# A change to a kernel

A Trainium2 kernel in raw Bass. Each change is traced through the code before it is run; then its result is given, and at the end why.

## The reference

~~~python
import numpy as np
import jax
import jax.numpy as jnp
def _softmax(x, axis=-1):
    return jax.nn.softmax(x, axis=axis)
def _gelu(x):
    return jax.nn.gelu(x, approximate=True)
def _silu(x):
    return jax.nn.silu(x)
def _sigmoid(x):
    return jax.nn.sigmoid(x)
def _layernorm(x, axis=-1, eps=1e-05):
    m = jnp.mean(x, axis=axis, keepdims=True)
    v = jnp.var(x, axis=axis, keepdims=True)
    return (x - m) / jnp.sqrt(v + eps)
def _scatter_add(tgt, idx, src, axis=0):
    return tgt.at[idx].add(src)
def _segment_sum(src, seg, n):
    return jax.ops.segment_sum(src, seg, n)
kernel_name = 'mk_adj_resnorm_d1_adj_r2_75c012'
def setup_inputs(seed: int=0):
    np.random.seed(seed)
    _w = jnp.asarray
    def _rec_inputs():
        import jax
        import jax.numpy as jnp
        _gk = jax.random.key(seed)
        x = 0.0002279 + 0.9999 * jax.random.normal(jax.random.fold_in(_gk, 1), (8192, 128), jnp.float32)
        _a = jax.random.bernoulli(jax.random.fold_in(_gk, 2), 0.000488281, (8192, 8192))
        adj = _a.astype(jnp.int32)
        return (x, adj)
    x, adj = _rec_inputs()
    def _L0_gnn_setup():
        import jax, jax.numpy as jnp
        import numpy as np
        N = 4096
        IN_F = 128
        OUT_F = 128
        ALPHA = 0.2
        NEG_FILL = -9000000000000000.0
        key = jax.random.key(seed)
        k_adj, k_h, k_w, k_a = jax.random.split(key, 4)
        adj = jax.random.randint(k_adj, (N, N), 0, 2, dtype=jnp.int32)
        h = jax.random.normal(k_h, (N, IN_F), dtype=jnp.float32)
        W = jax.random.normal(k_w, (IN_F, OUT_F), dtype=jnp.float32) * (2.0 / (IN_F + OUT_F)) ** 0.5
        a = jax.random.normal(k_a, (2 * OUT_F, 1), dtype=jnp.float32) * (2.0 / (2 * OUT_F + 1)) ** 0.5
        return {'adj': adj, 'h': h, 'W': W, 'a': a}
    _L0_gnn_all = _L0_gnn_setup()
    _L0_gnn_in = {k: v for k, v in _L0_gnn_all.items() if k in ('W', 'a')}
    del _L0_gnn_all
    return {'x': x, 'adj': adj, 'L0_gnn_W': _L0_gnn_in['W'], 'L0_gnn_a': _L0_gnn_in['a']}
def reference(x, adj, L0_gnn_W, L0_gnn_a):
    import jax
    import jax.numpy as jnp
    def _L0_gnn_ref(adj, h, W, a):
        import jax, jax.numpy as jnp
        import numpy as np
        N = 4096
        IN_F = 128
        OUT_F = 128
        ALPHA = 0.2
        NEG_FILL = -9000000000000000.0
        Wh = h @ W
        Wh1 = Wh @ a[:OUT_F, :]
        Wh2 = Wh @ a[OUT_F:, :]
        e = jax.nn.leaky_relu(Wh1 + Wh2.T, ALPHA)
        attention = jnp.where(adj > 0, e, jnp.float32(NEG_FILL))
        attention = jax.nn.softmax(attention, axis=1)
        h_prime = attention @ Wh
        return jax.nn.elu(h_prime)
    x = _layernorm(x + _L0_gnn_ref(adj, x, L0_gnn_W, L0_gnn_a), axis=-1)
    return x
_drawn_inputs = setup_inputs
def setup_inputs(seed=0):
    import zlib
    import numpy as np
    out = dict(_drawn_inputs(seed))
    spreads = {}
    factors = {}
    for name, (base, spread) in spreads.items():
        noise = np.random.default_rng([zlib.crc32(name.encode()), seed]).standard_normal(out[name].shape)
        drawn = base * np.exp(spread * noise) if base else spread * noise
        out[name] = jnp.asarray(drawn.astype(out[name].dtype))
    for name, factor in factors.items():
        out[name] = (out[name] * factor).astype(out[name].dtype)
    return out
~~~

## The kernel

This version passes the check below.

~~~python
from contextlib import ExitStack
import concourse.bass as bass
from concourse import mybir
ALU = mybir.AluOpType
ACT = mybir.ActivationFunctionType
AX = mybir.AxisListType
F32 = mybir.dt.float32
BF16 = mybir.dt.bfloat16
I32 = mybir.dt.int32
RMAX = bass.bass_isa.ReduceOp.max
P = 128
ALPHA = 0.2
EPS = 1e-05
def gat_norm(nc, adj_t, x_t, x, w, w_t, a_t, out):
    N, F = x.shape
    JT = N // P
    IT = 4
    GW = IT * P
    G = N // GW
    CJ = adj_t.shape[2] // GW
    C = JT // CJ
    R = 4
    SW = C // R
    FV = F + 1
    BANK = 512
    HALF = 2
    with ExitStack() as ctx:
        def sb(name, shape, dt=F32):
            return ctx.enter_context(nc.sbuf_tensor(name, shape, dt))
        def sem(name):
            return ctx.enter_context(nc.semaphore(name))
        adj_ring = sb("adj_ring", [P, R, CJ, GW], I32)
        edge_ring = sb("edge_ring", [P, R, CJ, GW], BF16)
        wgt_ring = sb("wgt_ring", [P, R, CJ, GW])
        gamma = sb("gamma", [P, G, GW])
        vals = sb("vals", [P, JT, FV])
        beta = sb("beta", [P, JT])
        w_ext = sb("w_ext", [P, FV])
        w_tr = sb("w_tr", [P, F])
        a_sb = sb("a_sb", [P, 2])
        a_cols = sb("a_cols", [P, FV])
        wa1 = sb("wa1", [P, P])
        tmax_p = sb("tmax_p", [P, 1])
        tmax = sb("tmax", [P, 1])
        neg8 = sb("neg8", [P, 1])
        neg2 = sb("neg2", [P, 1])
        eps_sb = sb("eps_sb", [P, 1])
        xsum4 = sb("xsum4", [P, R])
        xsum = sb("xsum", [P, 1])
        xmean = sb("xmean", [P, P])
        wh_mean = sb("wh_mean", [P, 1, F])
        x_in = sb("x_in", [P, IT, F])
        lone = sb("lone", [P, IT, 1])
        den = sb("den", [P, IT, 1])
        rden = sb("rden", [P, IT, 1])
        agg = sb("agg", [P, IT, F])
        unif = sb("unif", [P, IT, F])
        neg = sb("neg", [P, IT, F])
        expd = sb("expd", [P, IT, F])
        res = sb("res", [P, IT, F])
        stats = sb("stats", [P, IT, 6])
        mdif = sb("mdif", [P, IT, 1])
        msum = sb("msum", [P, IT, 1])
        vsum = sb("vsum", [P, IT, 1])
        mean = sb("mean", [P, IT, 1])
        sdev = sb("sdev", [P, IT, 1])
        rstd = sb("rstd", [P, IT, 1])
        y_out = sb("y_out", [P, IT, F])
        psum = ctx.enter_context(nc.psum_tensor("psum", [P, 8, BANK], F32))
        xt_flat = wgt_ring[:, :, :, :].rearrange("p r q i -> p (r q i)")
        s_small = sem("s_small")
        s_xt = [sem(f"s_xt{r}") for r in range(R)]
        s_adj = [sem(f"s_adj{r}") for r in range(R)]
        s_eps = sem("s_eps")
        s_acols = sem("s_acols")
        s_wa = sem("s_wa")
        s_wasb = sem("s_wasb")
        s_wh = sem("s_wh")
        s_wh_dve = sem("s_wh_dve")
        s_wh_act = sem("s_wh_act")
        s_s = sem("s_s")
        s_sclip = sem("s_sclip")
        s_gamma = sem("s_gamma")
        s_tp = sem("s_tp")
        s_tmax = sem("s_tmax")
        s_neg = sem("s_neg")
        s_beta = sem("s_beta")
        s_vals = sem("s_vals")
        s_xs = sem("s_xs")
        s_xsum = sem("s_xsum")
        s_mean = sem("s_mean")
        s_meansb = sem("s_meansb")
        s_edge = sem("s_edge")
        s_wgt = sem("s_wgt")
        s_used = sem("s_used")
        s_bank = sem("s_bank")
        s_epi = sem("s_epi")
        s_neg_h = sem("s_neg_h")
        s_exp = sem("s_exp")
        s_var = sem("s_var")
        s_sd = sem("s_sd")
        s_rstd = sem("s_rstd")
        s_xin = sem("s_xin")
        s_xused = sem("s_xused")
        s_y = sem("s_y")
        s_out = sem("s_out")
        s_yfree = sem("s_yfree")
        x_rows = x.rearrange("(g t p) f -> g p t f", t=IT, p=P)
        out_rows = out.rearrange("(g t p) f -> g p t f", t=IT, p=P)
        block = ctx.enter_context(nc.Block())
        @block.sync
        def _(sp):
            sp.dma_start(w_ext[:, 0:F], w).then_inc(s_small, 16)
            sp.dma_start(w_tr[:, :], w_t).then_inc(s_small, 16)
            sp.dma_start(a_sb[:, :], a_t).then_inc(s_small, 16)
            for r in range(R):
                sp.dma_start(xt_flat[:, r * CJ * GW:(r + 1) * CJ * GW],
                             x_t[:, r * CJ * GW:(r + 1) * CJ * GW]).then_inc(s_xt[r], 16)
            for r in range(R):
                sp.dma_start(adj_ring[:, r].rearrange("p q i -> p (q i)"), adj_t[r]).then_inc(s_adj[r], 16)
            with sp.Fori(1, G * SW) as k:
                for r in range(R):
                    sp.wait_ge(s_edge, k * R + (r + 1 - R))
                    sp.dma_start(adj_ring[:, r].rearrange("p q i -> p (q i)"),
                                 adj_t[bass.ds(k * R + r, 1)].rearrange("o p n -> (o p) n")).then_inc(s_adj[r], 16)
        @block.gpsimd
        def _(pool):
            pool.sem_inc(s_yfree, 1)
            pool.wait_ge(s_tp, 1)
            nc.gpsimd.partition_all_reduce(tmax[:, :], tmax_p[:, :], P, RMAX).then_inc(s_tmax, 1)
            pool.dma_start(x_in[:, :, :], x_rows[0]).then_inc(s_xin, 16)
            with pool.Fori(0, G - 1) as g:
                pool.wait_ge(s_xused, g + 1)
                pool.dma_start(x_in[:, :, :], x_rows[bass.ds(g + 1, 1)].rearrange("o p t f -> (o p) t f")
                               ).then_inc(s_xin, 16)
                pool.wait_ge(s_y, g + 1)
                pool.dma_start(out_rows[bass.ds(g, 1)].rearrange("o p t f -> (o p) t f"), y_out[:, :, :]
                               ).then_inc(s_out, 16)
                pool.wait_ge(s_out, g * 16 + 16)
                pool.sem_inc(s_yfree, 1)
            pool.wait_ge(s_y, G)
            pool.dma_start(out_rows[G - 1], y_out[:, :, :]).then_inc(s_out, 16)
            pool.wait_ge(s_out, 16 * G)
        @block.scalar
        def _(act):
            for r in range(R):
                act.wait_ge(s_xt[r], 16)
                nc.scalar.activation(edge_ring[:, r].rearrange("p q i -> p (q i)"),
                                     xt_flat[:, r * CJ * GW:(r + 1) * CJ * GW], ACT.Copy,
                                     accum_out=xsum4[:, r:r + 1]).then_inc(s_xs, 1)
                for b in range(4 * r + 1, 4 * r + 4, 2):
                    act.wait_ge(s_wh, b + 1)
                    nc.scalar.copy(vals[:, 4 * b:4 * b + 4, :].rearrange("p (k h) f -> p k (h f)", h=HALF),
                                   psum[:, 2:4, 0:HALF * FV]).then_inc(s_wh_act, 1)
            act.wait_ge(s_neg, 2)
            nc.scalar.activation(beta[:, :], vals[:, :, F], ACT.Exp, bias=neg8[:, :],
                                 scale=1 - ALPHA).then_inc(s_beta, 1)
            act.wait_ge(s_beta, 1)
            nc.scalar.activation(vals[:, :, F], vals[:, :, F], ACT.Exp, bias=neg2[:, :],
                                 scale=ALPHA).then_inc(s_beta, 1)
            for g in range(G):
                act.wait_ge(s_sclip, g + 1)
                nc.scalar.activation(gamma[:, g, :], gamma[:, g, :], ACT.Exp,
                                     scale=-(1 - ALPHA)).then_inc(s_gamma, 1)
            def edges(k):
                for r in range(R):
                    act.wait_ge(s_adj[r], k * 16 + 16)
                    if not (isinstance(k, int) and k == 0):
                        act.wait_ge(s_wgt, k * R + (r + 1 - R))
                    nc.scalar.activation(edge_ring[:, r].rearrange("p q i -> p (q i)"),
                                         adj_ring[:, r].rearrange("p q i -> p (q i)"), ACT.Relu).then_inc(s_edge, 1)
            def epilogue(g):
                act.wait_ge(s_neg_h, g + 1)
                nc.scalar.activation(expd[:, :, :], neg[:, :, :], ACT.Exp).then_inc(s_exp, 1)
                act.wait_ge(s_var, g + 1)
                nc.scalar.activation(sdev[:, :, :], vsum[:, :, :], ACT.Sqrt, bias=eps_sb[:, :], scale=1.0 / F).then_inc(s_sd, 1)
            edges(0)
            with act.Fori(1, SW) as k:
                edges(k)
            with act.Fori(0, G - 1) as g:
                edges((g + 1) * SW)
                epilogue(g)
                with act.Fori(1, SW) as k:
                    edges((g + 1) * SW + k)
            epilogue(G - 1)
        @block.vector
        def _(dve):
            nc.vector.memset(eps_sb[:, :], EPS).then_inc(s_eps, 1)
            dve.wait_ge(s_small, 48)
            nc.vector.tensor_copy(a_cols[:, 0:P], a_sb[:, 0:1].to_broadcast([P, P])).then_inc(s_acols, 1)
            nc.vector.tensor_copy(a_cols[:, P:FV], a_sb[:, 1:2]).then_inc(s_acols, 1)
            dve.wait_ge(s_wa, 1)
            nc.vector.tensor_copy(wa1[:, :], psum[:, 4, 0:P]).then_inc(s_wasb, 1)
            nc.vector.tensor_copy(w_ext[:, F:FV], psum[:, 4, P:FV]).then_inc(s_wasb, 1)
            for b in range(0, JT // 4, 2):
                dve.wait_ge(s_wh, b + 1)
                nc.vector.tensor_copy(vals[:, 4 * b:4 * b + 4, :].rearrange("p (k h) f -> p k (h f)", h=HALF),
                                      psum[:, 0:2, 0:HALF * FV]).then_inc(s_wh_dve, 1)
            dve.wait_ge(s_wh_dve, JT // 8)
            dve.wait_ge(s_wh_act, JT // 8)
            nc.vector.tensor_reduce(tmax_p[:, :], vals[:, :, F], AX.X, ALU.max).then_inc(s_tp, 1)
            dve.wait_ge(s_xs, R)
            nc.vector.tensor_reduce(xsum[:, :], xsum4[:, :], AX.X, ALU.add).then_inc(s_xsum, 1)
            dve.wait_ge(s_xsum, 1)
            nc.vector.tensor_scalar(xmean[:, :], xsum[:, 0:1].to_broadcast([P, P]), 1.0 / N, None,
                                    ALU.mult).then_inc(s_xsum, 1)
            dve.wait_ge(s_tmax, 1)
            nc.vector.tensor_scalar(neg8[:, :], tmax[:, :], -(1 - ALPHA), None, ALU.mult).then_inc(s_neg, 1)
            nc.vector.tensor_scalar(neg2[:, :], tmax[:, :], -ALPHA, None, ALU.mult).then_inc(s_neg, 1)
            for g in range(G):
                dve.wait_ge(s_s, g + 1)
                nc.vector.tensor_scalar(gamma[:, g, :], psum[:, 4 + g % 4, :], tmax[:, 0:1], 0.0,
                                        ALU.add, ALU.max).then_inc(s_sclip, 1)
            dve.wait_ge(s_beta, 2)
            nc.vector.tensor_tensor(vals[:, :, 0:F], vals[:, :, 0:F],
                                    vals[:, :, F:FV].to_broadcast([P, JT, F]), ALU.mult).then_inc(s_vals, 1)
            dve.wait_ge(s_mean, 1)
            nc.vector.tensor_copy(wh_mean[:, 0, :], psum[:, 0, 0:F]).then_inc(s_bank, 2)
            dve.wait_ge(s_gamma, G)
            def weights(g, sweep):
                for r in range(R):
                    c = g * C + sweep * R + r
                    dve.wait_ge(s_edge, c + 1)
                    dve.wait_ge(s_used, c + 1)
                    for q in range(CJ):
                        jt = sweep * R * CJ + r * CJ + q
                        gam = gamma[:, g, :] if isinstance(g, int) else \
                            gamma[:, bass.ds(g, 1), :].rearrange("p o i -> p (o i)")
                        bet = beta[:, jt:jt + 1] if isinstance(jt, int) else beta[:, bass.ds(jt, 1)]
                        op = nc.vector.scalar_tensor_tensor(
                            out=wgt_ring[:, r, q, :], in0=gam, scalar=bet, in1=edge_ring[:, r, q, :],
                            op0=ALU.max, op1=ALU.min)
                    op.then_inc(s_wgt, 1)
            STEPS = 13
            def epilogue(g, par):
                b0 = 4 * par
                num = psum[:, b0:b0 + IT, 0:F]
                dps = psum[:, b0:b0 + IT, F:FV]
                e0 = g * STEPS
                dve.wait_ge(s_used, (g + 1) * C + R)
                nc.vector.tensor_scalar(lone[:, :, :], dps, 0.0, None, ALU.is_equal).then_inc(s_epi, 1)
                dve.wait_ge(s_epi, e0 + 1)
                nc.vector.tensor_tensor(den[:, :, :], dps, lone[:, :, :], ALU.add).then_inc(s_epi, 1)
                dve.wait_ge(s_epi, e0 + 2)
                nc.vector.reciprocal(rden[:, :, :], den[:, :, :]).then_inc(s_epi, 1)
                dve.wait_ge(s_epi, e0 + 3)
                nc.vector.tensor_tensor(agg[:, :, :], num, rden[:, :, :].to_broadcast([P, IT, F]),
                                        ALU.mult).then_inc(s_bank, 1)
                nc.vector.tensor_tensor(unif[:, :, :], wh_mean[:, :, :].to_broadcast([P, IT, F]),
                                        lone[:, :, :].to_broadcast([P, IT, F]), ALU.mult).then_inc(s_epi, 1)
                dve.wait_ge(s_epi, e0 + 4)
                dve.wait_ge(s_bank, g + 3)
                nc.vector.tensor_tensor(agg[:, :, :], agg[:, :, :], unif[:, :, :], ALU.add).then_inc(s_epi, 1)
                dve.wait_ge(s_epi, e0 + 5)
                nc.vector.tensor_scalar(neg[:, :, :], agg[:, :, :], 0.0, None, ALU.min).then_inc(s_neg_h, 1)
                dve.wait_ge(s_xin, g * 16 + 16)
                nc.vector.tensor_scalar(agg[:, :, :], agg[:, :, :], 0.0, -1.0, ALU.max, ALU.add).then_inc(s_epi, 1)
                dve.wait_ge(s_epi, e0 + 6)
                nc.vector.tensor_tensor(agg[:, :, :], agg[:, :, :], x_in[:, :, :], ALU.add).then_inc(s_xused, 1)
                dve.wait_ge(s_xused, g + 1)
                dve.wait_ge(s_exp, g + 1)
                nc.vector.tensor_tensor(res[:, :, :], agg[:, :, :], expd[:, :, :], ALU.add).then_inc(s_epi, 1)
                dve.wait_ge(s_epi, e0 + 7)
                for t in range(IT):
                    op = nc.vector.bn_stats(stats[:, t, :], res[:, t, :])
                op.then_inc(s_epi, 1)
                dve.wait_ge(s_epi, e0 + 8)
                nc.vector.tensor_tensor(mdif[:, :, :], stats[:, :, 1:2], stats[:, :, 4:5], ALU.subtract).then_inc(s_epi, 1)
                nc.vector.tensor_tensor(msum[:, :, :], stats[:, :, 1:2], stats[:, :, 4:5], ALU.add).then_inc(s_epi, 1)
                nc.vector.tensor_tensor(vsum[:, :, :], stats[:, :, 2:3], stats[:, :, 5:6], ALU.add).then_inc(s_epi, 1)
                dve.wait_ge(s_epi, e0 + 11)
                nc.vector.scalar_tensor_tensor(out=mdif[:, :, :], in0=mdif[:, :, :], scalar=F / 4, in1=mdif[:, :, :],
                                               op0=ALU.mult, op1=ALU.mult).then_inc(s_epi, 1)
                nc.vector.tensor_scalar(mean[:, :, :], msum[:, :, :], 0.5, None, ALU.mult).then_inc(s_epi, 1)
                dve.wait_ge(s_epi, e0 + 13)
                nc.vector.tensor_tensor(vsum[:, :, :], vsum[:, :, :], mdif[:, :, :], ALU.add).then_inc(s_var, 1)
                dve.wait_ge(s_sd, g + 1)
                nc.vector.reciprocal(rstd[:, :, :], sdev[:, :, :]).then_inc(s_rstd, 1)
                dve.wait_ge(s_rstd, g + 1)
                dve.wait_ge(s_yfree, g + 1)
                for t in range(IT):
                    op = nc.vector.tensor_scalar(y_out[:, t, :], res[:, t, :], mean[:, t, 0:1], rstd[:, t, 0:1],
                                                 ALU.subtract, ALU.mult)
                op.then_inc(s_y, 1)
            weights(0, 0)
            with dve.Fori(1, SW) as k:
                weights(0, k)
            with dve.Fori(0, G // 2 - 1) as m:
                for par in range(2):
                    weights(m * 2 + (par + 1), 0)
                    epilogue(m * 2 + par, par)
                    with dve.Fori(1, SW) as k:
                        weights(m * 2 + (par + 1), k)
            weights(G - 1, 0)
            epilogue(G - 2, 0)
            with dve.Fori(1, SW) as k:
                weights(G - 1, k)
            epilogue(G - 1, 1)
        @block.tensor
        def _(pe):
            pe.wait_ge(s_small, 48)
            pe.wait_ge(s_acols, 2)
            nc.tensor.matmul(psum[:, 4, 0:FV], w_tr[:, :], a_cols[:, :], start=True, stop=True).then_inc(s_wa, 1)
            pe.wait_ge(s_wasb, 2)
            for b in range(JT // 4):
                if b % 4 == 0:
                    pe.wait_ge(s_xt[b // 4], 16)
                if b >= 2:
                    pe.wait_ge([s_wh_dve, s_wh_act][b % 2], b // 2)
                for q in range(4):
                    jt = 4 * b + q
                    bank = 2 * (b % 2) + q // HALF
                    op = nc.tensor.matmul(psum[:, bank, (q % HALF) * FV:(q % HALF + 1) * FV],
                                          xt_flat[:, jt * P:(jt + 1) * P], w_ext[:, :], start=True, stop=True)
                op.then_inc(s_wh, 1)
            for g in range(G):
                if g >= 4:
                    pe.wait_ge(s_sclip, g - 3)
                op = nc.tensor.matmul(psum[:, 4 + g % 4, :], wa1[:, :], xt_flat[:, g * GW:(g + 1) * GW],
                                      start=True, stop=True)
                op.then_inc(s_s, 1)
            pe.wait_ge(s_xsum, 2)
            pe.wait_ge(s_wh_dve, JT // 8)
            nc.tensor.matmul(psum[:, 0, 0:F], xmean[:, :], w_ext[:, 0:F], start=True, stop=True).then_inc(s_mean, 1)
            pe.wait_ge(s_vals, 1)
            pe.sem_inc(s_used, R)
            def products(g, par, sweep):
                for r in range(R):
                    pe.wait_ge(s_wgt, g * C + sweep * R + (r + 1))
                    for q in range(CJ):
                        jt = sweep * (R * CJ) + (r * CJ + q)
                        first = isinstance(jt, int) and jt == 0
                        last = isinstance(jt, int) and jt == JT - 1
                        v = vals[:, jt, :] if isinstance(jt, int) else \
                            vals[:, bass.ds(jt, 1), :].rearrange("p o f -> p (o f)")
                        for t in range(IT):
                            op = nc.tensor.matmul(psum[:, 4 * par + t, 0:FV], wgt_ring[:, r, q, t * P:(t + 1) * P], v,
                                                  start=first, stop=last)
                    op.then_inc(s_used, 1)
            with pe.Fori(0, G // 2) as m:
                for par in range(2):
                    pe.wait_ge(s_bank, m * 2 + (par + 1))
                    products(m * 2 + par, par, 0)
                    with pe.Fori(1, SW - 1) as k:
                        products(m * 2 + par, par, k)
                    products(m * 2 + par, par, SW - 1)
def kernel(x, adj, L0_gnn_W, L0_gnn_a):
    import numpy as np
    import concourse.bacc as bacc
    from concourse.bass_utils import run_bass_kernel_spmd
    x = np.ascontiguousarray(x)
    adj = np.asarray(adj)
    w = np.ascontiguousarray(L0_gnn_W)
    n = x.shape[0]
    rows, tiles = 512, 4
    adj_t = adj.reshape(n // rows, rows, n // (tiles * 128), tiles, 128).transpose(0, 2, 4, 3, 1)
    arrays = {
        "adj_t": np.ascontiguousarray(adj_t).reshape(-1, 128, tiles * rows),
        "x_t": np.ascontiguousarray(x.T),
        "x": x,
        "w": w,
        "w_t": np.ascontiguousarray(w.T),
        "a_t": np.ascontiguousarray(np.asarray(L0_gnn_a).reshape(2, -1).T),
    }
    nc = bacc.Bacc("TRN2", target_bir_lowering=False, num_devices=1)
    args = [nc.dram_tensor(k, v.shape, mybir.dt.from_np(v.dtype), kind="ExternalInput").ap()
            for k, v in arrays.items()]
    out = nc.dram_tensor("out", x.shape, F32, kind="ExternalOutput").ap()
    gat_norm(nc, *args, out)
    r = run_bass_kernel_spmd(nc, [arrays], core_ids=[0])
    return r.results[0]["out"]
~~~

## The check

Each version is built for the chip and then run in the instruction-level simulator with its race detector on. The run must end, and the outputs must be finite and agree with the reference within bounds. A version can fail by a data race, a semaphore race, a deadlock, NaN or inf, wrong values, a read of memory that it has not written, or a refusal by the build. The simulator fills memory that was never written with NaN and refuses most reads of bytes that still belong to an earlier tile.

## Change 1, to the kernel above

~~~diff
--- before.py
+++ after.py
@@ -22,6 +22,8 @@
     R = 4
     SW = C // R
     FV = F + 1
+    FX = F + 2
+    XD = 8
     BANK = 512
     HALF = 2
     with ExitStack() as ctx:
@@ -33,17 +35,19 @@
         edge_ring = sb("edge_ring", [P, R, CJ, GW], BF16)
         wgt_ring = sb("wgt_ring", [P, R, CJ, GW])
         gamma = sb("gamma", [P, G, GW])
-        vals = sb("vals", [P, JT, FV])
+        gamma_rows = sb("gamma_rows", [JT, P])
+        vals = sb("vals", [P, JT, FX])
         beta = sb("beta", [P, JT])
-        w_ext = sb("w_ext", [P, FV])
+        clip = sb("clip", [P, JT])
+        w_ext = sb("w_ext", [P, FX])
         w_tr = sb("w_tr", [P, F])
         a_sb = sb("a_sb", [P, 2])
-        a_cols = sb("a_cols", [P, FV])
         wa1 = sb("wa1", [P, P])
+        ident = sb("ident", [P, P])
+        ones = sb("ones", [1, P])
         tmax_p = sb("tmax_p", [P, 1])
-        tmax = sb("tmax", [P, 1])
-        neg8 = sb("neg8", [P, 1])
-        neg2 = sb("neg2", [P, 1])
+        tmax_1 = sb("tmax_1", [1, 1])
+        tmax = sb("tmax", [P, 3])
         eps_sb = sb("eps_sb", [P, 1])
         xsum4 = sb("xsum4", [P, R])
         xsum = sb("xsum", [P, 1])
@@ -67,33 +71,42 @@
         rstd = sb("rstd", [P, IT, 1])
         y_out = sb("y_out", [P, IT, F])
         psum = ctx.enter_context(nc.psum_tensor("psum", [P, 8, BANK], F32))
+        gamma_dram = nc.dram_tensor("gamma_dram", [JT, P], F32, kind="Internal").ap()
         xt_flat = wgt_ring[:, :, :, :].rearrange("p r q i -> p (r q i)")
+        XC = N // XD
+        SLOT = CJ * GW
         s_small = sem("s_small")
-        s_xt = [sem(f"s_xt{r}") for r in range(R)]
+        s_xt = [sem(f"s_xt{r}") for r in range(XD)]
         s_adj = [sem(f"s_adj{r}") for r in range(R)]
-        s_eps = sem("s_eps")
-        s_acols = sem("s_acols")
+        s_const = sem("s_const")
+        s_id0 = sem("s_id0")
+        s_ident = sem("s_ident")
         s_wa = sem("s_wa")
         s_wasb = sem("s_wasb")
         s_wh = sem("s_wh")
         s_wh_dve = sem("s_wh_dve")
         s_wh_act = sem("s_wh_act")
-        s_s = sem("s_s")
-        s_sclip = sem("s_sclip")
+        s_s0 = sem("s_s0")
+        s_clip = sem("s_clip")
+        s_clip_t = sem("s_clip_t")
+        s_gamma0 = sem("s_gamma0")
+        s_gamma_row = sem("s_gamma_row")
+        s_gamma_st = sem("s_gamma_st")
         s_gamma = sem("s_gamma")
         s_tp = sem("s_tp")
+        s_tpt = sem("s_tpt")
+        s_t1 = sem("s_t1")
+        s_tb = sem("s_tb")
         s_tmax = sem("s_tmax")
-        s_neg = sem("s_neg")
         s_beta = sem("s_beta")
         s_vals = sem("s_vals")
         s_xs = sem("s_xs")
         s_xsum = sem("s_xsum")
         s_mean = sem("s_mean")
-        s_meansb = sem("s_meansb")
         s_edge = sem("s_edge")
         s_wgt = sem("s_wgt")
         s_used = sem("s_used")
-        s_bank = sem("s_bank")
+        s_bank = [sem(f"s_bank{p}") for p in range(2)]
         s_epi = sem("s_epi")
         s_neg_h = sem("s_neg_h")
         s_exp = sem("s_exp")
@@ -110,14 +123,15 @@
         block = ctx.enter_context(nc.Block())
         @block.sync
         def _(sp):
-            sp.dma_start(w_ext[:, 0:F], w).then_inc(s_small, 16)
-            sp.dma_start(w_tr[:, :], w_t).then_inc(s_small, 16)
-            sp.dma_start(a_sb[:, :], a_t).then_inc(s_small, 16)
-            for r in range(R):
-                sp.dma_start(xt_flat[:, r * CJ * GW:(r + 1) * CJ * GW],
-                             x_t[:, r * CJ * GW:(r + 1) * CJ * GW]).then_inc(s_xt[r], 16)
+            for r in range(XD):
+                sp.dma_start(xt_flat[:, r * XC:(r + 1) * XC], x_t[:, r * XC:(r + 1) * XC]).then_inc(s_xt[r], 16)
             for r in range(R):
                 sp.dma_start(adj_ring[:, r].rearrange("p q i -> p (q i)"), adj_t[r]).then_inc(s_adj[r], 16)
+            sp.wait_ge(s_gamma_row, 1)
+            sp.dma_start(gamma_dram, gamma_rows[:, :]).then_inc(s_gamma_st, 16)
+            sp.wait_ge(s_gamma_st, 16)
+            sp.dma_start(gamma[:, 1:G, :].rearrange("p g i -> p (g i)"),
+                         gamma_dram.rearrange("t p -> (t p)")[GW:N].partition_broadcast(P)).then_inc(s_gamma, 16)
             with sp.Fori(1, G * SW) as k:
                 for r in range(R):
                     sp.wait_ge(s_edge, k * R + (r + 1 - R))
@@ -125,9 +139,11 @@
                                  adj_t[bass.ds(k * R + r, 1)].rearrange("o p n -> (o p) n")).then_inc(s_adj[r], 16)
         @block.gpsimd
         def _(pool):
+            nc.gpsimd.memset(ident[:, :], 0.0).then_inc(s_id0, 1)
+            pool.wait_ge(s_id0, 1)
+            nc.gpsimd.affine_select(out=ident[:, :], in_=ident[:, :], compare_op=ALU.not_equal, fill=1.0, base=0,
+                                    pattern=[[-1, P]], channel_multiplier=1).then_inc(s_ident, 1)
             pool.sem_inc(s_yfree, 1)
-            pool.wait_ge(s_tp, 1)
-            nc.gpsimd.partition_all_reduce(tmax[:, :], tmax_p[:, :], P, RMAX).then_inc(s_tmax, 1)
             pool.dma_start(x_in[:, :, :], x_rows[0]).then_inc(s_xin, 16)
             with pool.Fori(0, G - 1) as g:
                 pool.wait_ge(s_xused, g + 1)
@@ -138,101 +154,117 @@
                                ).then_inc(s_out, 16)
                 pool.wait_ge(s_out, g * 16 + 16)
                 pool.sem_inc(s_yfree, 1)
-            pool.wait_ge(s_y, G)
-            pool.dma_start(out_rows[G - 1], y_out[:, :, :]).then_inc(s_out, 16)
-            pool.wait_ge(s_out, 16 * G)
         @block.scalar
         def _(act):
+            act.dma_start(w_tr[:, :], w_t).then_inc(s_small, 16)
+            act.dma_start(a_sb[:, :], a_t).then_inc(s_small, 16)
+            act.dma_start(w_ext[:, 0:F], w).then_inc(s_small, 16)
+            def edges(c, r, first=False):
+                act.wait_ge(s_adj[r], c * 16 + 16)
+                if not first:
+                    act.wait_ge(s_wgt, c * R + (r + 1 - R))
+                nc.scalar.activation(edge_ring[:, r].rearrange("p q i -> p (q i)"),
+                                     adj_ring[:, r].rearrange("p q i -> p (q i)"), ACT.Relu).then_inc(s_edge, 1)
             for r in range(R):
-                act.wait_ge(s_xt[r], 16)
+                for k in range(r * XD // R, (r + 1) * XD // R):
+                    act.wait_ge(s_xt[k], 16)
                 nc.scalar.activation(edge_ring[:, r].rearrange("p q i -> p (q i)"),
-                                     xt_flat[:, r * CJ * GW:(r + 1) * CJ * GW], ACT.Copy,
+                                     xt_flat[:, r * SLOT:(r + 1) * SLOT], ACT.Copy,
                                      accum_out=xsum4[:, r:r + 1]).then_inc(s_xs, 1)
                 for b in range(4 * r + 1, 4 * r + 4, 2):
                     act.wait_ge(s_wh, b + 1)
                     nc.scalar.copy(vals[:, 4 * b:4 * b + 4, :].rearrange("p (k h) f -> p k (h f)", h=HALF),
-                                   psum[:, 2:4, 0:HALF * FV]).then_inc(s_wh_act, 1)
-            act.wait_ge(s_neg, 2)
-            nc.scalar.activation(beta[:, :], vals[:, :, F], ACT.Exp, bias=neg8[:, :],
+                                   psum[:, 2:4, 0:HALF * FX]).then_inc(s_wh_act, 1)
+            act.wait_ge(s_tmax, 3)
+            nc.scalar.activation(beta[:, :], vals[:, :, F], ACT.Exp, bias=tmax[:, 1:2],
                                  scale=1 - ALPHA).then_inc(s_beta, 1)
             act.wait_ge(s_beta, 1)
-            nc.scalar.activation(vals[:, :, F], vals[:, :, F], ACT.Exp, bias=neg2[:, :],
+            nc.scalar.activation(vals[:, :, F], vals[:, :, F], ACT.Exp, bias=tmax[:, 2:3],
                                  scale=ALPHA).then_inc(s_beta, 1)
-            for g in range(G):
-                act.wait_ge(s_sclip, g + 1)
-                nc.scalar.activation(gamma[:, g, :], gamma[:, g, :], ACT.Exp,
-                                     scale=-(1 - ALPHA)).then_inc(s_gamma, 1)
-            def edges(k):
+            act.wait_ge(s_clip, 1)
+            nc.scalar.activation(gamma[:, 0, :], gamma[:, 0, :], ACT.Exp, scale=-(1 - ALPHA)).then_inc(s_gamma0, 1)
+            edges(0, 0, True)
+            act.wait_ge(s_clip_t, 1)
+            nc.scalar.activation(gamma_rows[:, :], psum[0:JT, 6, 0:P], ACT.Exp,
+                                 scale=-(1 - ALPHA)).then_inc(s_gamma_row, 1)
+            for r in range(1, R):
+                edges(0, r, True)
+            with act.Fori(1, SW) as k:
                 for r in range(R):
-                    act.wait_ge(s_adj[r], k * 16 + 16)
-                    if not (isinstance(k, int) and k == 0):
-                        act.wait_ge(s_wgt, k * R + (r + 1 - R))
-                    nc.scalar.activation(edge_ring[:, r].rearrange("p q i -> p (q i)"),
-                                         adj_ring[:, r].rearrange("p q i -> p (q i)"), ACT.Relu).then_inc(s_edge, 1)
-            def epilogue(g):
+                    edges(k, r)
+            def exp_h(g):
                 act.wait_ge(s_neg_h, g + 1)
                 nc.scalar.activation(expd[:, :, :], neg[:, :, :], ACT.Exp).then_inc(s_exp, 1)
+            def sqrt_var(g):
                 act.wait_ge(s_var, g + 1)
-                nc.scalar.activation(sdev[:, :, :], vsum[:, :, :], ACT.Sqrt, bias=eps_sb[:, :], scale=1.0 / F).then_inc(s_sd, 1)
-            edges(0)
-            with act.Fori(1, SW) as k:
-                edges(k)
+                nc.scalar.activation(sdev[:, :, :], vsum[:, :, :], ACT.Sqrt, bias=eps_sb[:, :],
+                                     scale=1.0 / F).then_inc(s_sd, 1)
             with act.Fori(0, G - 1) as g:
-                edges((g + 1) * SW)
-                epilogue(g)
-                with act.Fori(1, SW) as k:
-                    edges((g + 1) * SW + k)
-            epilogue(G - 1)
+                for sweep in range(SW):
+                    for r in range(R):
+                        edges((g + 1) * SW + sweep, r)
+                    if sweep == 0:
+                        exp_h(g)
+                    if sweep == 1:
+                        sqrt_var(g)
+            exp_h(G - 1)
+            sqrt_var(G - 1)
+            act.wait_ge(s_y, G)
+            act.dma_start(out_rows[G - 1], y_out[:, :, :]).then_inc(s_out, 16)
+            act.wait_ge(s_out, 16 * G)
         @block.vector
         def _(dve):
-            nc.vector.memset(eps_sb[:, :], EPS).then_inc(s_eps, 1)
-            dve.wait_ge(s_small, 48)
-            nc.vector.tensor_copy(a_cols[:, 0:P], a_sb[:, 0:1].to_broadcast([P, P])).then_inc(s_acols, 1)
-            nc.vector.tensor_copy(a_cols[:, P:FV], a_sb[:, 1:2]).then_inc(s_acols, 1)
+            nc.vector.memset(eps_sb[:, :], EPS).then_inc(s_const, 1)
+            nc.vector.memset(ones[:, :], 1.0).then_inc(s_const, 1)
             dve.wait_ge(s_wa, 1)
-            nc.vector.tensor_copy(wa1[:, :], psum[:, 4, 0:P]).then_inc(s_wasb, 1)
-            nc.vector.tensor_copy(w_ext[:, F:FV], psum[:, 4, P:FV]).then_inc(s_wasb, 1)
+            nc.vector.tensor_copy(w_ext[:, F:F + 1], psum[:, 4, 1:2]).then_inc(s_wasb, 1)
+            nc.vector.tensor_copy(w_ext[:, F + 1:FX], psum[:, 4, 0:1]).then_inc(s_wasb, 1)
+            nc.vector.tensor_copy(wa1[:, :], psum[:, 4, 0:1].to_broadcast([P, P])).then_inc(s_wasb, 1)
             for b in range(0, JT // 4, 2):
                 dve.wait_ge(s_wh, b + 1)
                 nc.vector.tensor_copy(vals[:, 4 * b:4 * b + 4, :].rearrange("p (k h) f -> p k (h f)", h=HALF),
-                                      psum[:, 0:2, 0:HALF * FV]).then_inc(s_wh_dve, 1)
+                                      psum[:, 0:2, 0:HALF * FX]).then_inc(s_wh_dve, 1)
             dve.wait_ge(s_wh_dve, JT // 8)
             dve.wait_ge(s_wh_act, JT // 8)
             nc.vector.tensor_reduce(tmax_p[:, :], vals[:, :, F], AX.X, ALU.max).then_inc(s_tp, 1)
+            dve.wait_ge(s_tpt, 1)
+            nc.vector.tensor_reduce(tmax_1[:, :], psum[0:1, 6, 0:P], AX.X, ALU.max).then_inc(s_t1, 1)
             dve.wait_ge(s_xs, R)
             nc.vector.tensor_reduce(xsum[:, :], xsum4[:, :], AX.X, ALU.add).then_inc(s_xsum, 1)
+            dve.wait_ge(s_tb, 1)
+            nc.vector.tensor_scalar(tmax[:, 1:2], psum[:, 7, 0:1], -(1 - ALPHA), None, ALU.mult).then_inc(s_tmax, 1)
+            nc.vector.tensor_scalar(tmax[:, 2:3], psum[:, 7, 0:1], -ALPHA, None, ALU.mult).then_inc(s_tmax, 1)
+            nc.vector.tensor_copy(tmax[:, 0:1], psum[:, 7, 0:1]).then_inc(s_tmax, 1)
+            dve.wait_ge(s_tmax, 3)
+            dve.wait_ge(s_s0, 1)
+            nc.vector.tensor_scalar(gamma[:, 0, :], psum[:, 5, :], tmax[:, 0:1], 0.0,
+                                    ALU.add, ALU.max).then_inc(s_clip, 1)
+            nc.vector.tensor_scalar(clip[:, :], vals[:, :, F + 1], tmax[:, 0:1], 0.0,
+                                    ALU.add, ALU.max).then_inc(s_clip, 1)
             dve.wait_ge(s_xsum, 1)
             nc.vector.tensor_scalar(xmean[:, :], xsum[:, 0:1].to_broadcast([P, P]), 1.0 / N, None,
                                     ALU.mult).then_inc(s_xsum, 1)
-            dve.wait_ge(s_tmax, 1)
-            nc.vector.tensor_scalar(neg8[:, :], tmax[:, :], -(1 - ALPHA), None, ALU.mult).then_inc(s_neg, 1)
-            nc.vector.tensor_scalar(neg2[:, :], tmax[:, :], -ALPHA, None, ALU.mult).then_inc(s_neg, 1)
-            for g in range(G):
-                dve.wait_ge(s_s, g + 1)
-                nc.vector.tensor_scalar(gamma[:, g, :], psum[:, 4 + g % 4, :], tmax[:, 0:1], 0.0,
-                                        ALU.add, ALU.max).then_inc(s_sclip, 1)
             dve.wait_ge(s_beta, 2)
-            nc.vector.tensor_tensor(vals[:, :, 0:F], vals[:, :, 0:F],
-                                    vals[:, :, F:FV].to_broadcast([P, JT, F]), ALU.mult).then_inc(s_vals, 1)
-            dve.wait_ge(s_mean, 1)
-            nc.vector.tensor_copy(wh_mean[:, 0, :], psum[:, 0, 0:F]).then_inc(s_bank, 2)
-            dve.wait_ge(s_gamma, G)
             def weights(g, sweep):
                 for r in range(R):
                     c = g * C + sweep * R + r
+                    if isinstance(g, int) and g == 0:
+                        jts = slice((sweep * R + r) * CJ, (sweep * R + r + 1) * CJ)
+                        nc.vector.tensor_tensor(vals[:, jts, 0:F], vals[:, jts, 0:F],
+                                                vals[:, jts, F:F + 1].to_broadcast([P, CJ, F]),
+                                                ALU.mult).then_inc(s_vals, 1)
                     dve.wait_ge(s_edge, c + 1)
                     dve.wait_ge(s_used, c + 1)
                     for q in range(CJ):
-                        jt = sweep * R * CJ + r * CJ + q
+                        jt = (sweep * R + r) * CJ + q
                         gam = gamma[:, g, :] if isinstance(g, int) else \
                             gamma[:, bass.ds(g, 1), :].rearrange("p o i -> p (o i)")
-                        bet = beta[:, jt:jt + 1] if isinstance(jt, int) else beta[:, bass.ds(jt, 1)]
                         op = nc.vector.scalar_tensor_tensor(
-                            out=wgt_ring[:, r, q, :], in0=gam, scalar=bet, in1=edge_ring[:, r, q, :],
+                            out=wgt_ring[:, r, q, :], in0=gam, scalar=beta[:, jt:jt + 1], in1=edge_ring[:, r, q, :],
                             op0=ALU.max, op1=ALU.min)
                     op.then_inc(s_wgt, 1)
             STEPS = 13
-            def epilogue(g, par):
+            def attended(g, half, par):
                 b0 = 4 * par
                 num = psum[:, b0:b0 + IT, 0:F]
                 dps = psum[:, b0:b0 + IT, F:FV]
@@ -241,22 +273,23 @@
                 nc.vector.tensor_scalar(lone[:, :, :], dps, 0.0, None, ALU.is_equal).then_inc(s_epi, 1)
                 dve.wait_ge(s_epi, e0 + 1)
                 nc.vector.tensor_tensor(den[:, :, :], dps, lone[:, :, :], ALU.add).then_inc(s_epi, 1)
-                dve.wait_ge(s_epi, e0 + 2)
-                nc.vector.reciprocal(rden[:, :, :], den[:, :, :]).then_inc(s_epi, 1)
-                dve.wait_ge(s_epi, e0 + 3)
-                nc.vector.tensor_tensor(agg[:, :, :], num, rden[:, :, :].to_broadcast([P, IT, F]),
-                                        ALU.mult).then_inc(s_bank, 1)
                 nc.vector.tensor_tensor(unif[:, :, :], wh_mean[:, :, :].to_broadcast([P, IT, F]),
                                         lone[:, :, :].to_broadcast([P, IT, F]), ALU.mult).then_inc(s_epi, 1)
+                dve.wait_ge(s_epi, e0 + 3)
+                nc.vector.reciprocal(rden[:, :, :], den[:, :, :]).then_inc(s_epi, 1)
                 dve.wait_ge(s_epi, e0 + 4)
-                dve.wait_ge(s_bank, g + 3)
+                nc.vector.tensor_tensor(agg[:, :, :], num, rden[:, :, :].to_broadcast([P, IT, F]),
+                                        ALU.mult).then_inc(s_bank[par], 1)
+                dve.wait_ge(s_bank[par], half + 2)
                 nc.vector.tensor_tensor(agg[:, :, :], agg[:, :, :], unif[:, :, :], ALU.add).then_inc(s_epi, 1)
                 dve.wait_ge(s_epi, e0 + 5)
                 nc.vector.tensor_scalar(neg[:, :, :], agg[:, :, :], 0.0, None, ALU.min).then_inc(s_neg_h, 1)
-                dve.wait_ge(s_xin, g * 16 + 16)
                 nc.vector.tensor_scalar(agg[:, :, :], agg[:, :, :], 0.0, -1.0, ALU.max, ALU.add).then_inc(s_epi, 1)
                 dve.wait_ge(s_epi, e0 + 6)
+                dve.wait_ge(s_xin, g * 16 + 16)
                 nc.vector.tensor_tensor(agg[:, :, :], agg[:, :, :], x_in[:, :, :], ALU.add).then_inc(s_xused, 1)
+            def residual(g):
+                e0 = g * STEPS
                 dve.wait_ge(s_xused, g + 1)
                 dve.wait_ge(s_exp, g + 1)
                 nc.vector.tensor_tensor(res[:, :, :], agg[:, :, :], expd[:, :, :], ALU.add).then_inc(s_epi, 1)
@@ -274,6 +307,7 @@
                 nc.vector.tensor_scalar(mean[:, :, :], msum[:, :, :], 0.5, None, ALU.mult).then_inc(s_epi, 1)
                 dve.wait_ge(s_epi, e0 + 13)
                 nc.vector.tensor_tensor(vsum[:, :, :], vsum[:, :, :], mdif[:, :, :], ALU.add).then_inc(s_var, 1)
+            def normed(g):
                 dve.wait_ge(s_sd, g + 1)
                 nc.vector.reciprocal(rstd[:, :, :], sdev[:, :, :]).then_inc(s_rstd, 1)
                 dve.wait_ge(s_rstd, g + 1)
@@ -282,68 +316,69 @@
                     op = nc.vector.tensor_scalar(y_out[:, t, :], res[:, t, :], mean[:, t, 0:1], rstd[:, t, 0:1],
                                                  ALU.subtract, ALU.mult)
                 op.then_inc(s_y, 1)
+            def group(g, half, par):
+                weights(g, 0)
+                attended(g - 1 if isinstance(g, int) else g + -1, half, 1 - par)
+                weights(g, 1)
+                residual(g - 1 if isinstance(g, int) else g + -1)
+                weights(g, 2)
+                normed(g - 1 if isinstance(g, int) else g + -1)
+                weights(g, 3)
             weights(0, 0)
-            with dve.Fori(1, SW) as k:
-                weights(0, k)
+            dve.wait_ge(s_mean, 1)
+            nc.vector.tensor_copy(wh_mean[:, 0, :], psum[:, 4, 0:F]).then_inc(s_bank[1], 1)
+            for sweep in range(1, SW):
+                weights(0, sweep)
+            dve.wait_ge(s_gamma, 16)
             with dve.Fori(0, G // 2 - 1) as m:
-                for par in range(2):
-                    weights(m * 2 + (par + 1), 0)
-                    epilogue(m * 2 + par, par)
-                    with dve.Fori(1, SW) as k:
-                        weights(m * 2 + (par + 1), k)
-            weights(G - 1, 0)
-            epilogue(G - 2, 0)
-            with dve.Fori(1, SW) as k:
-                weights(G - 1, k)
-            epilogue(G - 1, 1)
+                group(m * 2 + 1, m, 1)
+                group(m * 2 + 2, m, 0)
+            group(G - 1, G // 2 - 1, 1)
+            attended(G - 1, G // 2 - 1, 1)
+            residual(G - 1)
+            normed(G - 1)
         @block.tensor
         def _(pe):
             pe.wait_ge(s_small, 48)
-            pe.wait_ge(s_acols, 2)
-            nc.tensor.matmul(psum[:, 4, 0:FV], w_tr[:, :], a_cols[:, :], start=True, stop=True).then_inc(s_wa, 1)
-            pe.wait_ge(s_wasb, 2)
+            nc.tensor.matmul(psum[:, 4, 0:2], w_tr[:, :], a_sb[:, :], start=True, stop=True).then_inc(s_wa, 1)
+            pe.wait_ge(s_wasb, 3)
             for b in range(JT // 4):
-                if b % 4 == 0:
-                    pe.wait_ge(s_xt[b // 4], 16)
+                if b % 2 == 0:
+                    pe.wait_ge(s_xt[b // 2], 16)
                 if b >= 2:
                     pe.wait_ge([s_wh_dve, s_wh_act][b % 2], b // 2)
                 for q in range(4):
                     jt = 4 * b + q
                     bank = 2 * (b % 2) + q // HALF
-                    op = nc.tensor.matmul(psum[:, bank, (q % HALF) * FV:(q % HALF + 1) * FV],
+                    op = nc.tensor.matmul(psum[:, bank, (q % HALF) * FX:(q % HALF + 1) * FX],
                                           xt_flat[:, jt * P:(jt + 1) * P], w_ext[:, :], start=True, stop=True)
                 op.then_inc(s_wh, 1)
-            for g in range(G):
-                if g >= 4:
-                    pe.wait_ge(s_sclip, g - 3)
-                op = nc.tensor.matmul(psum[:, 4 + g % 4, :], wa1[:, :], xt_flat[:, g * GW:(g + 1) * GW],
-                                      start=True, stop=True)
-                op.then_inc(s_s, 1)
+            nc.tensor.matmul(psum[:, 5, :], wa1[:, :], xt_flat[:, 0:GW], start=True, stop=True).then_inc(s_s0, 1)
+            pe.wait_ge(s_ident, 1)
+            pe.wait_ge(s_tp, 1)
+            nc.tensor.transpose(psum[0:1, 6, 0:P], tmax_p[:, :], ident[:, :]).then_inc(s_tpt, 1)
+            pe.wait_ge(s_const, 2)
+            pe.wait_ge(s_t1, 1)
+            nc.tensor.matmul(psum[:, 7, 0:1], ones[:, :], tmax_1[:, :], start=True, stop=True).then_inc(s_tb, 1)
+            pe.wait_ge(s_clip, 2)
+            nc.tensor.transpose(psum[0:JT, 6, 0:P], clip[:, :], ident[:, :]).then_inc(s_clip_t, 1)
             pe.wait_ge(s_xsum, 2)
-            pe.wait_ge(s_wh_dve, JT // 8)
-            nc.tensor.matmul(psum[:, 0, 0:F], xmean[:, :], w_ext[:, 0:F], start=True, stop=True).then_inc(s_mean, 1)
-            pe.wait_ge(s_vals, 1)
+            nc.tensor.matmul(psum[:, 4, 0:F], xmean[:, :], w_ext[:, 0:F], start=True, stop=True).then_inc(s_mean, 1)
             pe.sem_inc(s_used, R)
             def products(g, par, sweep):
                 for r in range(R):
-                    pe.wait_ge(s_wgt, g * C + sweep * R + (r + 1))
+                    pe.wait_ge(s_wgt, g * C + (sweep * R + r + 1))
                     for q in range(CJ):
-                        jt = sweep * (R * CJ) + (r * CJ + q)
-                        first = isinstance(jt, int) and jt == 0
-                        last = isinstance(jt, int) and jt == JT - 1
-                        v = vals[:, jt, :] if isinstance(jt, int) else \
-                            vals[:, bass.ds(jt, 1), :].rearrange("p o f -> p (o f)")
+                        jt = (sweep * R + r) * CJ + q
                         for t in range(IT):
-                            op = nc.tensor.matmul(psum[:, 4 * par + t, 0:FV], wgt_ring[:, r, q, t * P:(t + 1) * P], v,
-                                                  start=first, stop=last)
+                            op = nc.tensor.matmul(psum[:, 4 * par + t, 0:FV], wgt_ring[:, r, q, t * P:(t + 1) * P],
+                                                  vals[:, jt, 0:FV], start=(jt == 0), stop=(jt == JT - 1))
                     op.then_inc(s_used, 1)
             with pe.Fori(0, G // 2) as m:
                 for par in range(2):
-                    pe.wait_ge(s_bank, m * 2 + (par + 1))
-                    products(m * 2 + par, par, 0)
-                    with pe.Fori(1, SW - 1) as k:
-                        products(m * 2 + par, par, k)
-                    products(m * 2 + par, par, SW - 1)
+                    pe.wait_ge(s_bank[par], m + 1)
+                    for sweep in range(SW):
+                        products(m * 2 + par, par, sweep)
 def kernel(x, adj, L0_gnn_W, L0_gnn_a):
     import numpy as np
     import concourse.bacc as bacc
~~~

### Trace

**Step 1: hunks in order.**
- Constants: `FX = 130` and `XD = 8` are added.
- SBUF: `gamma_rows`, `clip`, `ident`, `ones` and `tmax_1` are new. `vals` and `w_ext` widen to FX, `tmax` becomes [P, 3], and `a_cols`, `neg8`, `neg2` go.
- Semaphores and DRAM: `gamma_dram` is new. `s_xt` has 8 entries, many names are replaced, and `s_bank` becomes a list of two.
- sync: x_t arrives in 8 pieces; gamma is stored to DRAM and broadcast back.
- gpsimd: builds `ident`; loses the all-reduce and the last store.
- scalar: issues the weight DMAs, one gamma row exp, one exp of PSUM bank 6, reordered edges and epilogue, and the last store.
- vector: the max goes through PE, clip is computed, `vals` is scaled by chunk, the epilogue is split into `attended`, `residual`, `normed`, and bank credits change.
- tensor: two transposes, a ones matmul, one gamma matmul, the mean in bank 4, and per-parity bank waits.

**Step 2: sizes.** JT = 64, CJ = 4, C = 16, SW = 4, G = 16, XC = 1024. The large SBUF buffers are 32 KiB (`adj_ring`), 16 (`edge_ring`), 32 (`wgt_ring`), 32 (`gamma`) and 32.5 (`vals`). The small ones add roughly 20 to 25 KiB, so space is no concern. HALF*FX = 260 fp32 columns fit in a bank of 512.

**Step 3: is each prologue operand written in time?** The three weight DMAs each add 16 to `s_small`, and PE waits for 48, so all have landed. The matmul `psum[:, 4, 0:2]` takes w_tr against a_sb, giving W·a1 and W·a2. DVE puts column 1 in `w_ext[:, F:F+1]` and column 0 in `w_ext[:, F+1:FX]`, and PE waits for `s_wasb` 3. `vals[:, :, F]` is therefore Wh2 and `vals[:, :, F+1]` is Wh1, which suit the max and `clip`. For b = 0, 2, .., 14 the x wait is on piece b // 2, and blocks b and b+1 cover 1024 columns. These agree.

**Step 4: is the max chain ordered and legal?** `tmax_p` is signalled by `s_tp`, and PE waits for it and for `s_ident`. The transpose gives [1, 128] in bank 6. DVE waits for `s_tpt`, reduces into `tmax_1`, and PE waits for `s_t1` and `s_const` 2 before the [1, P] by [1, 1] matmul into bank 7. DVE waits for `s_tb`, makes three writes to `tmax`, and waits for `s_tmax` 3. The second transpose into bank 6 waits for `s_clip` 2, which is behind the bank 6 read. Its output `psum[0:JT, 6, 0:P]` is [64, 128], as `gamma_rows` needs. No bank has two engines on it unordered here.

**Step 5: who waits on `s_gamma0`?** No line does. `weights(0, 0)` reads `gamma[:, 0, :]` after `dve.wait_ge(s_edge, 1)`, and that increment belongs to `edges(0, 0, True)`, which ACT issues after the gamma exp. The Trainium skill's PSUM page describes the ScalarE queue as strict FIFO, and its semaphore updates attached to an instruction fire on completion; the edge Relu over 2048 elements follows a 512-element exp. This order holds only through ACT's FIFO, so it is a weak spot rather than a clear fault.

**Step 6: the alias of x_t and `wgt_ring`.** `weights(0, 0)` writes over `xt_flat`. DVE has waited for all `s_wh` through the copies, for `s_s0` 1 and for `s_xs` R, so every reader of x_t is finished.

**Step 7: the bank credits.** Formerly the mean copy did `.then_inc(s_bank, 2)`, letting PE pass for groups 0 and 1. Now the copy reads:
`nc.vector.tensor_copy(wh_mean[:, 0, :], psum[:, 4, 0:F]).then_inc(s_bank[1], 1)`.
The PE loop reads `pe.wait_ge(s_bank[par], m + 1)`. At m = 0, par = 0 that is `s_bank[0] >= 1`. Which instruction supplies the first count of `s_bank[0]`?

The only other increment is in `attended`: `ALU.mult).then_inc(s_bank[par], 1)`. With par = 0 its first call is inside `group(1, 0, 1)`, as `attended(0, 0, 0)`. There is no `sem_inc` on `s_bank[0]` on any engine; the sem_incs are on `s_yfree` and `s_used` alone. The unchanged lines between the hunks, printed in the kernel above, hold no other `s_bank` increment.

The following wait in `attended`, `dve.wait_ge(s_bank[par], half + 2)`, needs 2 at half = 0 for par 0. After one `attended` increment the count would be 1. So this line too counts on an initial credit that nothing gives. For par = 1 the same arithmetic works: 1 from the mean copy plus 1 from `attended(1, 0, 1)`... The third argument there comes from `group(m * 2 + 2, m, 0)`, which gives `1 - 0 = 1`, and the wait is for 2. Only parity 0 lacks its credit.

**Step 8: does DVE reach that increment without PE?** PE performs `pe.sem_inc(s_used, R)`, leaving 4, then enters its loop and waits on `s_bank[0]`. DVE runs `weights(0, 0)`: c = 0..3 need `s_used` 1..4, all met. It waits for `s_mean`, copies, and raises `s_bank[1]` to 1. In `weights(0, 1)`, r = 0, c = 4, it meets `dve.wait_ge(s_used, 5)`. That fifth count comes only from `op.then_inc(s_used, 1)` in `products(0, 0, 0)`, which lies behind PE's wait. PE waits on DVE and DVE waits on PE.

ACT follows: after four edge operations in sweep 0 it can run `edges(1, r)` as `s_wgt` reaches 1..4, so `s_edge` reaches 8, then it stops at `s_wgt` 5. SP stops on `s_edge`, and gpsimd on `s_xused`.

**Step 9: remaining places, briefly.** The epilogue count stays at 13: lone 1, den 2, unif 3, rden 4, two agg steps 5 and 6, res 7, stats 8, then 9 to 13. The gamma path stores 64 rows of 128 in row order and waits for `s_gamma_st` 16 before reading back, as the skill's DMA page asks of dependent transfers; DVE waits for `s_gamma` 16 before group 1. `beta` is produced before `s_beta` 2, and DVE waits for it. Dropping PE's wait on `s_vals` leaves `s_wgt`, incremented later on the same DVE queue. None of these precedes the stop in step 8 with a certain fault.

**Step 10: weighing.** The missing credit on `s_bank[0]` stops every schedule at the first product group. The unwaited `s_gamma0` is at most possible, given FIFO order on ACT. The forecast is a deadlock between PE at `s_bank[0] >= 1` and DVE at `s_used >= 5`.

Verdict before the run: it deadlocks (chance of passing: 3 in 100).

### Result

The version deadlocked.

~~~text
DeadlockException: Deadlock detected!
simulate(): machine quiescent with 11 timeline(s) still parked — deadlock:
  Core 0: DVE waits for PE, PE waits for DVE.
  The program has branches, so an instruction said to be still to come may never run.
  Core 0: DVE is stuck at I-428 (TensorScalarPtr, kernel.py:262): s_used (Sem140) is 4 and must be >= 5. PE I-1238 (Matmult, kernel.py:374) would add 1, but comes 16 instructions after I-1878, where PE is stuck; 31 more instructions would add to it.
  Core 0: PE is stuck at I-1878 (FusedRegOps, just before kernel.py:374): s_bank0 (Sem141) is 0 and must be >= 1. DVE I-575 (TensorTensor, kernel.py:281) would add 1, but comes 104 instructions after I-428, where DVE is stuck; 1 more instruction would add to it.
  Core 0: ACT is stuck at I-213 (Activation, kernel.py:166): s_wgt (Sem139) is 4 and must be >= 5. DVE I-431 (TensorScalarPtr, kernel.py:262) would add 1, but comes 3 instructions after I-428, where DVE is stuck; 59 more instructions would add to it.
  Co
~~~

## Trying a fix

Steps 7 and 8 found it: PE at I-1878 needs `s_bank0` 1 and sees 0; DVE at I-428 needs `s_used` 5 and sees 4. ACT's `s_wgt` stop follows. Parity 0 needs one initial credit, given once both sets of `vals` copies release banks 0 to 3.

~~~diff
--- before.py
+++ after.py
@@ -227,4 +227,5 @@
             dve.wait_ge(s_wh_dve, JT // 8)
             dve.wait_ge(s_wh_act, JT // 8)
+            dve.sem_inc(s_bank[0], 1)
             nc.vector.tensor_reduce(tmax_p[:, :], vals[:, :, F], AX.X, ALU.max).then_inc(s_tp, 1)
             dve.wait_ge(s_tpt, 1)
~~~

PE can now enter group 0 and supply `s_used` 5. The count becomes 2 after `attended(0, 0, 0)`, matching `half + 2` and PE's next `m + 1`. The increment follows the waits for all copies out of banks 0 to 3. Residual risk lies in paths that the deadlock hid: the use of gamma's row broadcast, and the split epilogue. Their orders and counts hold when recounted, so a pass is likely. Chance of passing: 89 in 100.

The patched version stopped with an error in the simulator.

~~~text
RuntimeError: Attempt to update semaphore #152 s_out but it's being used by a software dma
~~~

### A second try, on top of the first

The message names no deadlock any more: the parity 0 credit cured the first fault, and another that it hid now shows. Semaphore 152, `s_out`, belongs to a software DMA, yet something else tries to update it. The gpsimd stores in `pool.Fori(0, G - 1)` increment `s_out`; these are software DMAs, since the Trainium skill's DMA page says that gpsimd always runs the software DGE. The change moved the last store to `act.dma_start(out_rows[G - 1], y_out[:, :, :]).then_inc(s_out, 16)`, a hardware DMA on the same semaphore. The repair needs a semaphore of its own for that store, waited to 16; this keeps the store on ACT. The earlier stores stay covered by the gpsimd wait `g * 16 + 16`. No other printed semaphore mixes gpsimd DMAs with another engine's increments.

~~~diff
--- before.py
+++ after.py
@@ -118,4 +118,5 @@
         s_y = sem("s_y")
         s_out = sem("s_out")
+        s_last = sem("s_last")
         s_yfree = sem("s_yfree")
         x_rows = x.rearrange("(g t p) f -> g p t f", t=IT, p=P)
@@ -211,6 +212,6 @@
             sqrt_var(G - 1)
             act.wait_ge(s_y, G)
-            act.dma_start(out_rows[G - 1], y_out[:, :, :]).then_inc(s_out, 16)
-            act.wait_ge(s_out, 16 * G)
+            act.dma_start(out_rows[G - 1], y_out[:, :, :]).then_inc(s_last, 16)
+            act.wait_ge(s_last, 16)
         @block.vector
         def _(dve):
~~~

With `s_last`, `s_out` is raised by gpsimd stores alone, 15 in all, each awaited there. ACT waits for its one store at 16, after `s_y` has reached G. One more semaphore still fits in the 256 on the core, of which some are reserved. What remains open is whether the comparison or the race detector objects to something after this stop; recounted, the orders behind `s_gamma0` and `wh_mean` both hold through later increments of the same queue. Chance of passing: 88 in 100.

The patched version passed the check.

The last run passed, so the parity 0 credit and the separate `s_last` suffice together; it proves neither alone, and the patched version was not run on a chip. The patch cures both faults: an initial credit is supplied, and ACT's store no longer raises a semaphore used by gpsimd's software DMAs. It gives up no part of the change.

## Why change 1 failed

A wait for an initial credit needs a producer that does not depend on that wait. Before the change, the copy into `wh_mean` did `.then_inc(s_bank, 2)`, so one counter admitted PE to groups 0 and 1.

The second fault has its own rule, borne out by the first try's run: a semaphore in use by a software DMA may not be updated from elsewhere. Before the change gpsimd issued every output store, so `s_out` had one kind of producer. The simulator refused the sharing, not the order: `s_y` reaches G only after `s_yfree` has reached G, which follows gpsimd's wait for its fifteenth store. What a chip would do with the shared semaphore is not shown by these runs.

A chip would hang on the missing credit too (not run): the code makes the waits unsatisfiable, and the Trainium skill's page on debugging hangs names unsatisfiable semaphore waits as a cause.

The trace in hindsight. The forecast was right, and by the true cause. Step 7 decided it by listing every increment of `s_bank[0]`; step 8 closed the cycle.

The trace missed the second fault, which the deadlock hid. Step 1 notes that the last store moves to scalar, but no step asks whether that store may share `s_out` with the gpsimd stores.

One number in step 2 is false: "roughly 20 to 25 KiB" for the small buffers. The printed shapes sum to 19,244 bytes, about 18.8 KiB; the conclusion on space is unaffected.

Step 5's doubt, that no line waits on `s_gamma0`, is not settled for a chip by the deadlock. The patched version keeps that order through the ACT queue and passed the check, which settles nothing about the chip.

To carry over. When one credit semaphore is split into one per parity, list for each new semaphore every increment that can occur before its first wait, and check that the starting credits once given together are given to each. When a DMA moves to another engine, check also which DMAs already use its semaphore.
